# Reordering of the value projection, value masking and query transpose within the attention pipeline slot on the tensor and scalar engines

A Trainium2 kernel in raw Bass, reviewed for correctness before it was run.

## The reference

~~~python
import numpy as np
import jax
import jax.numpy as jnp
def _softmax(x, axis=-1):
    return jax.nn.softmax(x, axis=axis)
def _gelu(x):
    return jax.nn.gelu(x, approximate=True)
def _silu(x):
    return jax.nn.silu(x)
def _sigmoid(x):
    return jax.nn.sigmoid(x)
def _layernorm(x, axis=-1, eps=1e-05):
    m = jnp.mean(x, axis=axis, keepdims=True)
    v = jnp.var(x, axis=axis, keepdims=True)
    return (x - m) / jnp.sqrt(v + eps)
def _scatter_add(tgt, idx, src, axis=0):
    return tgt.at[idx].add(src)
def _segment_sum(src, seg, n):
    return jax.ops.segment_sum(src, seg, n)
kernel_name = 'mk_vit_tower_d1_tok_img1024_r4_c116bf'
def setup_inputs(seed: int=0):
    np.random.seed(seed)
    _w = jnp.asarray
    def _rec_inputs():
        import jax
        import jax.numpy as jnp
        _rk = jax.random.key(seed)
        x = -0.000222058 + 0.999998 * jax.random.normal(jax.random.fold_in(_rk, 1), (64, 3, 64, 64), jnp.float32)
        return x
    x = _rec_inputs()
    def _L0_tok_setup():
        import jax, jax.numpy as jnp
        import numpy as np
        IMG, PS, C, OUT = (64, 16, 3, 256)
        NP = IMG // PS
        IN_FEAT = C * PS * PS
        key = jax.random.key(seed)
        k1, k2, k3, k4 = jax.random.split(key, 4)
        x = jax.random.normal(k1, (128, C, IMG, IMG), dtype=jnp.float32)
        W = jax.random.normal(k2, (OUT, IN_FEAT), dtype=jnp.float32) / np.sqrt(IN_FEAT)
        b = jax.random.normal(k3, (OUT,), dtype=jnp.float32) * 0.01
        pos_emb = jax.random.normal(k4, (NP * NP, OUT), dtype=jnp.float32)
        return {'x': x, 'W': W, 'b': b, 'pos_emb': pos_emb}
    _L0_tok_all = _L0_tok_setup()
    _L0_tok_in = {k: v for k, v in _L0_tok_all.items() if k in ('W', 'b', 'pos_emb')}
    del _L0_tok_all
    def _L0_attn_setup():
        import jax, jax.numpy as jnp
        import numpy as np
        D_MODEL = 256
        N_HEADS = 16
        HEAD_DIM = D_MODEL // N_HEADS
        KV_LATENT = 64
        LN_EPS = 1e-05
        def apply_rope(x):
            b, h, t, d = x.shape
            half = d // 2
            pos = jnp.arange(t, dtype=x.dtype)[:, None]
            inv_freq = 1.0 / 10000.0 ** (jnp.arange(half, dtype=x.dtype) / half)
            angles = pos * inv_freq[None, :]
            sin = jnp.sin(angles)[None, None]
            cos = jnp.cos(angles)[None, None]
            x1, x2 = (x[..., :half], x[..., half:])
            return jnp.concatenate([x1 * cos - x2 * sin, x1 * sin + x2 * cos], axis=-1)
        key = jax.random.key(seed)
        ks = jax.random.split(key, 6)
        d, L = (D_MODEL, KV_LATENT)
        s = 1.0 / np.sqrt(d)
        sl = 1.0 / np.sqrt(L)
        return {'x': jax.random.normal(ks[0], (2, 512, d), dtype=jnp.float32), 'W_q': jax.random.uniform(ks[1], (d, d), jnp.float32, -s, s), 'W_dkv': jax.random.uniform(ks[2], (d, L), jnp.float32, -s, s), 'W_uk': jax.random.uniform(ks[3], (L, d), jnp.float32, -sl, sl), 'W_uv': jax.random.uniform(ks[4], (L, d), jnp.float32, -sl, sl), 'W_o': jax.random.uniform(ks[5], (d, d), jnp.float32, -s, s), 'ln_gamma': jnp.ones((L,), jnp.float32), 'ln_beta': jnp.zeros((L,), jnp.float32)}
    _L0_attn_all = _L0_attn_setup()
    _L0_attn_in = {k: v for k, v in _L0_attn_all.items() if k in ('W_q', 'W_dkv', 'W_uk', 'W_uv', 'W_o', 'ln_gamma', 'ln_beta')}
    del _L0_attn_all
    def _L0_ffn_setup():
        import jax, jax.numpy as jnp
        import numpy as np
        DIM = 256
        INTER = 256
        N_EXPERTS = 8
        TOPK = 2
        N_SHARED = 2
        key = jax.random.key(seed)
        ks = jax.random.split(key, 10)
        s = 0.02
        return {'x': jax.random.normal(ks[0], (4, 512, DIM), dtype=jnp.float32), 'gate_w': jax.random.normal(ks[1], (N_EXPERTS, DIM), dtype=jnp.float32) * s, 'gate_bias': jax.random.normal(ks[2], (N_EXPERTS,), dtype=jnp.float32) * s, 'w1': jax.random.normal(ks[3], (N_EXPERTS, INTER, DIM), dtype=jnp.float32) * s, 'w3': jax.random.normal(ks[4], (N_EXPERTS, INTER, DIM), dtype=jnp.float32) * s, 'w2': jax.random.normal(ks[5], (N_EXPERTS, DIM, INTER), dtype=jnp.float32) * s, 'sw1': jax.random.normal(ks[6], (N_SHARED * INTER, DIM), dtype=jnp.float32) * s, 'sw3': jax.random.normal(ks[7], (N_SHARED * INTER, DIM), dtype=jnp.float32) * s, 'sw2': jax.random.normal(ks[8], (DIM, N_SHARED * INTER), dtype=jnp.float32) * s}
    _L0_ffn_all = _L0_ffn_setup()
    _L0_ffn_in = {k: v for k, v in _L0_ffn_all.items() if k in ('gate_w', 'gate_bias', 'w1', 'w3', 'w2', 'sw1', 'sw3', 'sw2')}
    del _L0_ffn_all
    return {'x': x, 'L0_tok_W': _L0_tok_in['W'], 'L0_tok_b': _L0_tok_in['b'], 'L0_tok_pos_emb': _L0_tok_in['pos_emb'], 'L0_attn_W_q': _L0_attn_in['W_q'], 'L0_attn_W_dkv': _L0_attn_in['W_dkv'], 'L0_attn_W_uk': _L0_attn_in['W_uk'], 'L0_attn_W_uv': _L0_attn_in['W_uv'], 'L0_attn_W_o': _L0_attn_in['W_o'], 'L0_attn_ln_gamma': _L0_attn_in['ln_gamma'], 'L0_attn_ln_beta': _L0_attn_in['ln_beta'], 'L0_ffn_gate_w': _L0_ffn_in['gate_w'], 'L0_ffn_gate_bias': _L0_ffn_in['gate_bias'], 'L0_ffn_w1': _L0_ffn_in['w1'], 'L0_ffn_w3': _L0_ffn_in['w3'], 'L0_ffn_w2': _L0_ffn_in['w2'], 'L0_ffn_sw1': _L0_ffn_in['sw1'], 'L0_ffn_sw3': _L0_ffn_in['sw3'], 'L0_ffn_sw2': _L0_ffn_in['sw2']}
def reference(x, L0_tok_W, L0_tok_b, L0_tok_pos_emb, L0_attn_W_q, L0_attn_W_dkv, L0_attn_W_uk, L0_attn_W_uv, L0_attn_W_o, L0_attn_ln_gamma, L0_attn_ln_beta, L0_ffn_gate_w, L0_ffn_gate_bias, L0_ffn_w1, L0_ffn_w3, L0_ffn_w2, L0_ffn_sw1, L0_ffn_sw3, L0_ffn_sw2):
    import jax
    import jax.numpy as jnp
    def _L0_tok_ref(x, W, b, pos_emb):
        import jax, jax.numpy as jnp
        import numpy as np
        IMG, PS, C, OUT = (64, 16, 3, 256)
        NP = IMG // PS
        IN_FEAT = C * PS * PS
        B = x.shape[0]
        p = x.reshape(B, C, NP, PS, NP, PS).transpose(0, 1, 2, 4, 3, 5)
        p = p.transpose(0, 2, 3, 1, 4, 5)
        p = p.reshape(B, NP * NP, IN_FEAT)
        out = jnp.einsum('bnf,of->bno', p, W) + b + pos_emb
        return out
    def _L0_attn_ref(x, W_q, W_dkv, W_uk, W_uv, W_o, ln_gamma, ln_beta):
        import jax, jax.numpy as jnp
        import numpy as np
        D_MODEL = 256
        N_HEADS = 16
        HEAD_DIM = D_MODEL // N_HEADS
        KV_LATENT = 64
        LN_EPS = 1e-05
        def apply_rope(x):
            b, h, t, d = x.shape
            half = d // 2
            pos = jnp.arange(t, dtype=x.dtype)[:, None]
            inv_freq = 1.0 / 10000.0 ** (jnp.arange(half, dtype=x.dtype) / half)
            angles = pos * inv_freq[None, :]
            sin = jnp.sin(angles)[None, None]
            cos = jnp.cos(angles)[None, None]
            x1, x2 = (x[..., :half], x[..., half:])
            return jnp.concatenate([x1 * cos - x2 * sin, x1 * sin + x2 * cos], axis=-1)
        b, t, _ = x.shape
        q = (x @ W_q).reshape(b, t, N_HEADS, HEAD_DIM).transpose(0, 2, 1, 3)
        lat = x @ W_dkv
        mu = jnp.mean(lat, axis=-1, keepdims=True)
        var = jnp.mean(jnp.square(lat - mu), axis=-1, keepdims=True)
        lat = (lat - mu) * jax.lax.rsqrt(var + LN_EPS) * ln_gamma + ln_beta
        k = (lat @ W_uk).reshape(b, t, N_HEADS, HEAD_DIM).transpose(0, 2, 1, 3)
        v = (lat @ W_uv).reshape(b, t, N_HEADS, HEAD_DIM).transpose(0, 2, 1, 3)
        q = apply_rope(q)
        k = apply_rope(k)
        scores = jnp.einsum('bhqd,bhkd->bhqk', q, k) / jnp.sqrt(jnp.float32(HEAD_DIM))
        causal = jnp.tril(jnp.ones((t, t), dtype=bool))
        scores = jnp.where(causal[None, None], scores, -jnp.inf)
        attn = jax.nn.softmax(scores, axis=-1)
        out = jnp.einsum('bhqk,bhkd->bhqd', attn, v)
        out = out.transpose(0, 2, 1, 3).reshape(b, t, D_MODEL)
        return out @ W_o
    def _L0_ffn_ref(x, gate_w, gate_bias, w1, w3, w2, sw1, sw3, sw2):
        import jax, jax.numpy as jnp
        import numpy as np
        DIM = 256
        INTER = 256
        N_EXPERTS = 8
        TOPK = 2
        N_SHARED = 2
        shape = x.shape
        xt = x.reshape(-1, shape[-1])
        scores = jax.nn.softmax((xt @ gate_w.T).astype(jnp.float32), axis=-1)
        _, idx = jax.lax.top_k(scores + gate_bias, TOPK)
        weights = jnp.take_along_axis(scores, idx, axis=1).astype(x.dtype)
        y = jnp.zeros_like(xt)
        for e in range(N_EXPERTS):
            gate_e = jnp.sum(jnp.where(idx == e, weights, 0.0), axis=1)
            h = jax.nn.silu(xt @ w1[e].T) * (xt @ w3[e].T)
            y = y + gate_e[:, None] * (h @ w2[e].T)
        z = jax.nn.silu(xt @ sw1.T) * (xt @ sw3.T) @ sw2.T
        return (y + z).reshape(shape)
    h = _L0_tok_ref(x, L0_tok_W, L0_tok_b, L0_tok_pos_emb)
    h = h + _L0_attn_ref(_layernorm(h, axis=-1), L0_attn_W_q, L0_attn_W_dkv, L0_attn_W_uk, L0_attn_W_uv, L0_attn_W_o, L0_attn_ln_gamma, L0_attn_ln_beta)
    h = h + _L0_ffn_ref(_layernorm(h, axis=-1), L0_ffn_gate_w, L0_ffn_gate_bias, L0_ffn_w1, L0_ffn_w3, L0_ffn_w2, L0_ffn_sw1, L0_ffn_sw3, L0_ffn_sw2)
    return h
_drawn_inputs = setup_inputs
def setup_inputs(seed=0):
    import zlib
    import numpy as np
    out = dict(_drawn_inputs(seed))
    spreads = {'L0_attn_ln_gamma': (1.0, 0.6), 'L0_attn_ln_beta': (0.0, 0.337)}
    factors = {'L0_tok_b': 7.317,
     'L0_ffn_gate_w': 8.0,
     'L0_ffn_gate_bias': 8.0,
     'L0_ffn_w1': 8.0,
     'L0_ffn_w3': 8.0,
     'L0_ffn_w2': 8.0,
     'L0_ffn_sw1': 3.419,
     'L0_ffn_sw3': 3.392,
     'L0_ffn_sw2': 3.357}
    for name, (base, spread) in spreads.items():
        noise = np.random.default_rng([zlib.crc32(name.encode()), seed]).standard_normal(out[name].shape)
        drawn = base * np.exp(spread * noise) if base else spread * noise
        out[name] = jnp.asarray(drawn.astype(out[name].dtype))
    for name, factor in factors.items():
        out[name] = (out[name] * factor).astype(out[name].dtype)
    return out
~~~

## The kernel before

This version passed the check below.

Parts that the change does not touch are left out, as marked.

~~~python
from contextlib import ExitStack
import numpy as np
import concourse.bass as bass
from concourse import mybir
F32 = mybir.dt.float32
F32R = mybir.dt.float32r
I32 = mybir.dt.int32
ALU = mybir.AluOpType
ACT = mybir.ActivationFunctionType
AX = mybir.AxisListType
P = 128
IMAGES, CH, IMG, PS = 64, 3, 64, 16
NP = IMG // PS
T = NP * NP
D = 256
KD = D // P
FEAT = CH * PS * PS
KF = FEAT // P
HEADS, HD = 16, 16
HALF = 2
HPH = HEADS // HALF
LAT = 64
TOKENS = IMAGES * T
TILES = TOKENS // P
IPT = P // T
QG = 32
IPG = P // QG
GROUPS = IPT // IPG
E, INTER, TOPK = 8, 256, 2
KI = INTER // P
SINTER = 2 * INTER
KS = SINTER // P
SLOT_TILES = TOKENS * TOPK // P + E
EPS = 1e-5
RING = 4
BLOCKS = SLOT_TILES // RING
C_ID = 0
C_TRI = C_ID + P
C_ONE = C_TRI + P
C_CQ = C_ONE + P
C_SQ = C_CQ + HD
C_CK = C_SQ + HD
C_SK = C_CK + HD
C_CAUSAL = C_SK + HD
C_LT = C_CAUSAL + T
C_THR = C_LT + E * E
C_TILE = C_THR + E
C_MHALF = C_TILE + SLOT_TILES
C_HEAD = C_MHALF + 1
C_IOTA = C_HEAD + HPH
C_ROW = C_IOTA + P
C_PAD = C_ROW + TOPK * TILES
C_END = C_PAD + SLOT_TILES
R_POS = 0
R_B = R_POS + D
R_GAM = R_B + D
R_BET = R_GAM + LAT
R_BIAS = R_BET + LAT
R_END = R_BIAS + E
# ... lines 60 to 71 left out
def stages(i, c):
    return {name: tile(i, c + ahead) for name, ahead in (("project", 3), ("spread", 2), ("attend", 1), ("close", 0), ("gate", -1))
            if exists(tile(i, c + ahead)[0])}
def slots(engine, slot):
# ... lines 76 to 82 left out
def build(nc, xp, w_emb, w_qd, w_kv, w_o, w_gs, w_s2, w_e13, w_e2, rows, consts, out):
    ctx = ExitStack()
    with ctx:
        def sb(name, shape, dt=F32):
            return ctx.enter_context(nc.sbuf_tensor(name, shape, dt))
        def sem(name):
            return ctx.enter_context(nc.semaphore(name))
        bank = [ctx.enter_context(nc.psum_tensor(f"bank{i}", [P, 512], F32)) for i in range(8)]
        pj = [bank[0:2], bank[2:4]]
        at = [bank[4:6], bank[6:8]]
        xn_rows = nc.dram_tensor("xn_rows", (TOKENS, D), F32).ap()
        y_rows = nc.dram_tensor("y_rows", (TOKENS * TOPK + P * SLOT_TILES, D), F32).ap()
# ... lines 95 to 119 left out
        NB = HALF * IPT
# ... lines 121 to 130 left out
        G = TILES * E
# ... lines 132 to 144 left out
        with ExitStack() as first:
            def sb_first(name, shape):
                return first.enter_context(nc.sbuf_tensor(name, shape, F32))
# ... lines 148 to 160 left out
        NCH = TOPK * TILES
# ... lines 162 to 183 left out
        PAIRS = TILES // 2
# ... lines 185 to 217 left out
                sp.dma_start(we2[:, g, :], w_e2[g]).then_inc(s["ld_e"], 16)
                sp.wait_ge(s["xn2_ok"], g + 1)
                sp.dma_start(xn_rows[g * P:(g + 1) * P, :], xn2[g % 2][:]).then_inc(xn2_free[g % 2], 16)
            for r in range(RING):
                sp.wait_ge(sct[r], 16 * BLOCKS)
            y_tok = y_rows[0:TOKENS * TOPK, :].rearrange("(g p k) d -> p g k d", p=P, k=TOPK)
            for r in range(4):
                sp.dma_start(yg[r], y_tok[:, 2 * r:2 * r + 2]).then_inc(yg_in[r], 16)
            for g in range(0, TILES, 2):
                sp.wait_ge(s["f_ok"], g // 2 + 1)
                sp.dma_start(out[g * P:(g + 1) * P, :], acc[:, g, :]).then_inc(s["out_a"], 16)
            sp.wait_ge(s["out_a"], 16 * PAIRS)
            sp.wait_ge(s["out_b"], 16 * PAIRS)
        @block.gpsimd
        def _(pool):
            for u in (0, 1):
                nc.gpsimd.memset(qT[u][:, HALF * P:], 0.0).then_inc(s["padded"], 1)
                nc.gpsimd.memset(lat[u][:, LAT:], 0.0).then_inc(s["padded"], 1)
            for u in (0, 1):
                nc.gpsimd.memset(xn2[u][:, 0:1], 0.0).then_inc(xn2_free[u], 16)
            def rstd(u, g, src, tag):
                pool.wait_ge(s[tag + "_var"], g + 1)
                nc.gpsimd.tensor_tensor(st[u][:, src + 1:src + 2], st[u][:, src:src + 1], cst[:, C_MHALF:C_MHALF + 1],
                                        ALU.pow).then_inc(s[tag + "_rstd"], 1)
            def slot(i, c):
                now = stages(i, c)
                if "spread" in now:
                    k, uk, _ = now["spread"]
                    pool.wait_ge(s["qs_ok"], k + 1)
                    for j in (0, 1):
                        nc.gpsimd.tensor_tensor(heads(qr[uk][:])[:, :, j, :], heads(qc[uk][:])[:, :, j, :],
                                                heads(qs[uk][:])[:, :, 1 - j, :], ALU.add).then_inc(s["qr_ok"], 1)
                if "project" in now:
                    a, ua, _ = now["project"]
                    rstd(ua, a, 8, "h")
                if "close" in now:
                    o, uo, _ = now["close"]
                    rstd(uo, o, 32, "h2")
                if "project" in now:
                    rstd(ua, a, 20, "l")
            pool.wait_ge(s["ld_const"], 16)
            slots(pool, slot)
            for n, (w, high, low) in enumerate(weight_blocks()[:E]):
                pool.wait_ge(s["w_high"], n + 1)
                nc.gpsimd.tensor_tensor(low, w, high.bitcast(F32), ALU.subtract).then_inc(s["w_low"], 1)
            pool.wait_ge(s["tok_ok"], 1)
            for u in (0, 1):
                pool.wait_ge(xn2_free[u], 16 * (1 + TILES // 2))
            def gather(j):
                nc.gpsimd.indirect_dma_start(
                    out=xg[j % RING], out_offset=None, in_=xn_rows,
                    in_offset=bass.IndirectOffsetOnAxis(ap=tb[:, 1, j:j + 1], axis=0)).then_inc(gat[j % RING], 16)
            def scatter(j):
                pool.wait_ge(s["y_ok"], j + 1)
                nc.gpsimd.indirect_dma_start(
                    out=y_rows, out_offset=bass.IndirectOffsetOnAxis(ap=tb[:, 2, j:j + 1], axis=0),
                    in_=ye[j % RING], in_offset=None).then_inc(sct[j % RING], 16)
            for j in range(RING):
                gather(j)
            pool.wait_ge(s["row_ok"], 1)
            for j in range(SLOT_TILES):
                if j + RING < SLOT_TILES:
                    pool.wait_ge(s["xgT_ps"], j + 1)
                    gather(j + RING)
                if j >= RING - 1:
                    scatter(j - RING + 1)
            for j in range(SLOT_TILES - RING + 1, SLOT_TILES):
                scatter(j)
        @block.scalar
        def _(act):
            act.dma_start(wemb[:, 0:KF // 2], w_emb[:, 0:KF // 2 * D]).then_inc(s["ld_emb0"], 16)
            act.dma_start(cst[:], consts).then_inc(s["ld_const"], 16)
            act.dma_start(xt[1][:], xp[1]).then_inc(x_in[1], 16)
            def copy(dst, src, ready, at, done):
                act.wait_ge(s[ready], at)
                nc.scalar.copy(dst, src).then_inc(s[done], 1)
            def v_blocks(u, g, hds):
                if hds[0] == 0:
                    act.wait_ge(s["padded"], 4)
                    act.wait_ge(s["vT_ps"], g + 1)
                for hd in hds:
                    m = nc.scalar.activation(vxT[u][:, :, hd, :], pj[u][0][:, 0:D].rearrange("p (a k) -> p a k", k=T),
                                             ACT.Copy, scale=cst[:, C_HEAD + hd:C_HEAD + hd + 1])
                if hds[-1] == HPH - 1:
                    m.then_inc(s["vT_ok"], 1)
            def vx_round(u, g, r):
                copy(vx[u][:, 4 * r:4 * r + 4, :].rearrange("p a b -> p (a b)"), vx_bank(u, r)[:],
                     "vx_ps", 4 * g + r + 1, "vx_ok")
            def exp(u, g):
                act.wait_ge(s["s_sub"], g + 1)
                nc.scalar.activation(sc[u][:], sc[u][:], ACT.Exp).then_inc(s["s_exp"], 1)
            def pT_copy(u, g):
                copy(pT[u][:], at[u][1][:], "pT_ps", g + 1, "pT_ok")
            def oT_copy(u, g):
                copy(oT[u][:].rearrange("p (i q) -> p i q", q=T), at[u][1][:].rearrange("p (i q) -> p i q", q=QG)[:, :, 0:T],
                     "oT_ps", g + 1, "oT_ok")
            def slot(i, c):
                now = stages(i, c)
                if "attend" in now:
                    q, uq, _ = now["attend"]
                    vx_round(uq, q, 0)
                if "spread" in now:
                    k, uk, _ = now["spread"]
                    copy(latT[uk][:], pj[uk][1][0:LAT, 0:P], "latT_ps", k + 1, "latT_ok")
                if "attend" in now:
                    for r in range(1, 4):
                        vx_round(uq, q, r)
                if "close" in now:
                    o, uo, _ = now["close"]
                    oT_copy(uo, o)
                if c == TILES - 1:
                    shared_T(1)
                if "spread" in now:
                    v_blocks(uk, k, (0, 1))
                if "project" in now:
                    a, ua, _ = now["project"]
                    copy(xnT[ua][:], pj[ua][1][:, 0:D], "xnT_ps", a + 1, "xnT_ok")
                if "spread" in now:
                    v_blocks(uk, k, (2, 3))
                if c == TILES - 2:
                    shared_T(0)
                if "attend" in now:
                    exp(uq, q)
                if "spread" in now:
                    v_blocks(uk, k, (4, 5))
                if "attend" in now:
                    pT_copy(uq, q)
                if "spread" in now:
                    v_blocks(uk, k, (6, 7))
                if c in (TILES - 3, TILES - 2):
                    shared(c - (TILES - 3))
                if "spread" in now:
                    copy(qT[uk][:, 0:D], pj[uk][0][:, 0:D], "qT_ps", k + 1, "qT_ok")
                if "close" in now:
                    copy(gxT[uo][:], at[uo][1][:, 0:D], "xn2T_ps", o + 1, "xn2T_ok")
                    nc.scalar.copy(xn2T[:, o, :], at[uo][1][:, 0:D]).then_inc(s["xn2T_kept"], 1)
            def shared(g):
                act.wait_ge(s["sh_ps"], g + 1)
                nc.scalar.activation(th[g % 2][:], pj[g % 2][0][:], ACT.Tanh, scale=0.5).then_inc(s["sh_tanh"], 1)
            def shared_T(g):
                copy(hsT[g % 2][:], shared_banks(g)[0][:], "hsT_ps", g + 1, "hsT_ok")
            slots(act, slot)
            act.wait_ge(s["d_max"], 1)
            nc.scalar.activation(rt[:, 0, :], rt[:, 0, :], ACT.Exp).then_inc(s["d_exp"], 1)
            act.wait_ge(s["ld_e"], 32 * E)
            blocks = iter(weight_blocks())
            def high_part():
                w, high, _ = next(blocks)
                nc.scalar.copy(high, w).then_inc(s["w_high"], 1)
            for _ in range(4):
                high_part()
            shared(2)
            high_part()
            for g in range(3, TILES):
                shared(g)
                shared_T(g - 1)
                for _ in range(3 if g < 5 else 1 if g < 6 else 0):
                    high_part()
            shared_T(TILES - 1)
            def experts(it, first=False, last=False):
                for u in range(RING):
                    j, b = RING * it + u, u % 2
                    if first and u == 0:
                        copy(xgT[0][:, 0, :], bank[0][:, 0:D], "xgT_ps", 1, "xgT_hi")
                        copy(xgT[1][:, 0, :], bank[1][:, 0:D], "xgT_ps", 2, "xgT_hi")
                        tanh(0, 0)
                        copy(xgT[0][:, 0, :], bank[0][:, 0:D], "xgT_ps", 3, "xgT_hi")
                    if not (last and u == RING - 1):
                        tanh(j + 1, 1 - b)
                    if not (last and u >= RING - 3):
                        copy(xgT[1 - b][:, 0, :], bank[1 - b][:, 0:D], "xgT_ps", j + 4, "xgT_hi")
                    copy(ehT[b][:, 0, :], bank[4 + b][:, 0:INTER], "ehT_ps", j + 1, "ehT_hi")
                    if not (first and u == 0):
                        result(it, u - 1)
                if last:
                    result(it, RING - 1)
            def tanh(j, b):
                act.wait_ge(s["eh_ps"], j + 1)
                nc.scalar.activation(et[b], bank[2 + b][:, 0:INTER], ACT.Tanh, scale=0.5).then_inc(s["e_tanh"], 1)
            def result(it, u):
                j, b = RING * it + u, u % 2
                n = it if u >= 0 else it - 1
                if later(n):
                    act.wait_ge(sct[u % RING], 16 * n)
                copy(ye[u % RING], bank[6 + b][:, 0:D], "y_ps", j + 1, "y_ok")
            experts(0, first=True)
            experts(1)
            with act.Fori(2, BLOCKS - 1) as it:
                experts(it)
            experts(BLOCKS - 1, last=True)
            for g in range(1, TILES, 2):
                act.wait_ge(s["f_ok"], g // 2 + 1)
                act.dma_start(out[g * P:(g + 1) * P, :], acc[:, g, :]).then_inc(s["out_b"], 16)
        @block.vector
        def _(dve):
            dve.wait_ge(s["ld_const"], 16)
            dve.wait_ge(s["ld_row"], 16)
            nc.vector.tensor_tensor(posb[:], row[:, R_POS:R_POS + D], row[:, R_B:R_B + D], ALU.add).then_inc(s["posb_ok"], 1)
            def stats(u, g, src, col, ready, tag):
                dve.wait_ge(s["posb_ok"], 1)
                dve.wait_ge(s[ready], g + 1)
                nc.vector.bn_stats(st[u][:, col:col + 6], src).then_inc(s[tag + "_stat"], 1)
                dve.wait_ge(s["posb_ok"], 1)
                dve.wait_ge(s[tag + "_stat"], g + 1)
                nc.vector.bn_aggr(st[u][:, col + 6:col + 8], st[u][:, col:col + 6]).then_inc(s[tag + "_aggr"], 1)
                dve.wait_ge(s[tag + "_aggr"], g + 1)
                nc.vector.tensor_scalar(st[u][:, col + 8:col + 9], st[u][:, col + 7:col + 8], EPS, None,
                                        ALU.add).then_inc(s[tag + "_var"], 1)
            def normed(u, g, dst, src, col, tag, done):
                dve.wait_ge(s[tag + "_rstd"], g + 1)
                nc.vector.tensor_scalar(dst, src, st[u][:, col + 6:col + 7], st[u][:, col + 9:col + 10],
                                        ALU.subtract, ALU.mult).then_inc(s[done], 1)
            def embedded(u, g):
                dve.wait_ge(s["emb"], g + 1)
                nc.vector.tensor_tensor(acc[:, g, :], pj[u][0][:, 0:D], posb[:], ALU.add).then_inc(s["h_ok"], 1)
                stats(u, g, acc[:, g, :], 0, "h_ok", "h")
            def latent(u, g):
                normed(u, g, lat[u][:, 0:LAT], pj[u][0][:, D:D + LAT], 12, "l", "l_norm")
                dve.wait_ge(s["l_norm"], g + 1)
                nc.vector.tensor_tensor(latg[u][:], lat[u][:, 0:LAT], row[:, R_GAM:R_GAM + LAT], ALU.mult).then_inc(s["l_gam"], 1)
                dve.wait_ge(s["l_gam"], g + 1)
                nc.vector.tensor_tensor(lat[u][:, 0:LAT], latg[u][:], row[:, R_BET:R_BET + LAT], ALU.add).then_inc(s["lat_ok"], 1)
            def turn(u, ps, dst, col, ok):
                nc.vector.tensor_tensor(by_head(dst[u][:]), by_head(ps), bc(cst[:, col:col + HD], HEADS, 1),
                                        ALU.mult).then_inc(s[ok], 1)
            def turned(u, g, c, sn, r, tag):
                dve.wait_ge(s[tag + "s_ok"], g + 1)
                for j in (0, 1):
                    nc.vector.tensor_tensor(heads(r[u][:])[:, :, j, :], heads(c[u][:])[:, :, j, :],
                                            heads(sn[u][:])[:, :, 1 - j, :], ALU.add).then_inc(s[tag + "r_ok"], 1)
            def rope_q(u, g):
                turn(u, pj[u][0][:, 0:D], qc, C_CQ, "qc_ok")
                turn(u, pj[u][0][:, 0:D], qs, C_SQ, "qs_ok")
            def k_blocks(u, g, hf):
# ... lines 452 to 486 left out
            def slot(i, c):
                now = stages(i, c)
                if "close" in now:
                    o, uo, no = now["close"]
                    attended(uo, o)
                if "spread" in now:
                    k, uk, _ = now["spread"]
                    rope_q(uk, k)
                if "gate" in now:
                    p, up, _ = now["gate"]
                    logits(up, p)
                if "project" in now:
                    a, ua, _ = now["project"]
                    embedded(ua, a)
                if "attend" in now:
                    q, uq, _ = now["attend"]
                    masked(uq, q)
                if "project" in now:
                    normed(ua, a, xn[ua][:], acc[:, a, :], 0, "h", "xn_ok")
                if "attend" in now:
                    row_max(uq, q)
                if "spread" in now:
                    dve.wait_ge(s["k_ps"], k + 1)
                    turn(uk, pj[uk][1][:, 0:D], kc, C_CK, "kc_ok")
                if "attend" in now:
                    less_max(uq, q)
                if "spread" in now:
                    turn(uk, pj[uk][1][:, 0:D], ks, C_SK, "ks_ok")
                if "close" in now:
                    residual(uo, o)
                if "spread" in now:
                    turned(uk, k, kc, ks, kr, "k")
                if "close" in now:
                    stats(uo, o, acc[:, o, :], 24, "h2_ok", "h2")
                if "project" in now:
                    stats(ua, a, pj[ua][0][:, D:D + LAT], 12, "qlat", "l")
                if "attend" in now:
                    row_sum(uq, q)
                if "close" in now:
                    norm2(uo, o, no)
                if "spread" in now:
                    k_blocks(uk, k, 0)
                if "attend" in now:
                    row_factor(uq, q)
                if "project" in now:
                    latent(ua, a)
                if "spread" in now:
                    k_blocks(uk, k, 1)
                if c == TILES - 3:
                    shared(0)
# ... lines 537 to 678 left out
        def _(pe):
# ... lines 680 to 692 left out
                    pe.wait_ge(s["qT_ok"], g - 1)
                for k in range(KF):
                    if first and k == KF // 2:
                        pe.wait_ge(s["ld_emb1"], 16)
                    m = nc.tensor.matmul(pj[u][0][:, 0:D], xt[u][:, k, :], wemb[:, k, :], start=k == 0, stop=k == KF - 1)
                m.then_inc(s["emb"], 1)
                if first:
                    pe.wait_ge(s["ld_const"], 16)
                    pe.wait_ge(s["ld_qd"], 16)
                    pe.wait_ge(s["ld_kv"], 16)
                    pe.wait_ge(s["padded"], 4)
            def xn_t(u, g, n):
                pe.wait_ge(s["xn_ok"], g + 1)
                if later(n):
                    pe.wait_ge(s["kx_ok"], 2 * g - 2)
                transposed(pj[u][1], xn[u], KD, "xnT_ps")
            def q_latent(u, g):
                pe.wait_ge(s["xnT_ok"], g + 1)
                product(pj[u][0][:, 0:D + LAT], list(zip(blocks_of(xnT[u], KD), [wqd[:, k, :] for k in range(KD)])))\
                    .then_inc(s["qlat"], 1)
            def latent_t(u, g):
                pe.wait_ge(s["lat_ok"], g + 1)
                nc.tensor.transpose(pj[u][1][:, 0:P], lat[u][:], ident).then_inc(s["latT_ps"], 1)
            def keys(u, g):
                pe.wait_ge(s["latT_ok"], g + 1)
                product(pj[u][1][:, 0:D], [(latT[u][:], wkv[:, 0:D])]).then_inc(s["k_ps"], 1)
            def values_t(u, g):
                pe.wait_ge(s["qs_ok"], g + 1)
                for hf in range(HALF):
                    m = product(pj[u][0][:, hf * P:(hf + 1) * P], [(wkv[:, D + hf * P:D + (hf + 1) * P], latT[u][:])])
                m.then_inc(s["vT_ps"], 1)
            def k_t(u, g):
                pe.wait_ge(s["kr_ok"], 2 * (g + 1))
                transposed(pj[u][1], kr[u], HALF, "kT_ps")
            def q_t(u, g):
                pe.wait_ge(s["qr_ok"], 2 * (g + 1))
                pe.wait_ge(s["vT_ok"], g + 1)
                transposed(pj[u][0], qr[u], HALF, "qT_ps")
            def values(u, g, n, rounds):
                for r in rounds:
                    if r == 0 and later(n):
                        pe.wait_ge(s["xn2T_kept"], g - 1)
                    elif r == 1 and later(n):
                        pe.wait_ge(s["lg_ok"], g - 1)
                    elif r == 2:
                        pe.wait_ge(s["vx_ok"], 4 * g + 1)
                    elif r == 3:
                        pe.wait_ge(s["vx_ok"], 4 * g + 3)
                    for q in range(4):
                        m = nc.tensor.transpose(vx_bank(u, r)[:, q * P:(q + 1) * P],
                                                vxT[u][:, 4 * r + q].rearrange("p h k -> p (h k)"), ident)
                    m.then_inc(s["vx_ps"], 1)
            def by_image(b, queries, blocks):
                for hf in range(HALF):
                    for gr in range(GROUPS):
                        c = (hf * GROUPS + gr) * P
                        for n in range(IPG):
                            im = gr * IPG + n
                            m = nc.tensor.matmul(b[n * QG:(n + 1) * QG, c:c + P], queries(hf, im), blocks(hf * IPT + im),
                                                 start=True, stop=True, tile_position=(0, n * QG))
                return m
            def scores(u, g):
                pe.wait_ge(s["kx_ok"], 2 * (g + 1))
                pe.wait_ge(s["qT_ok"], g + 1)
                pe.wait_ge(s["vx_ok"], 4 * g + 2)
                by_image(at[u][0], lambda hf, im: qT[u][:, hf * P + im * T:hf * P + im * T + QG],
                         lambda n: kx[u][:, n].rearrange("p h k -> p (h k)")).then_inc(s["s_ps"], 1)
            def exps_t(u, g):
                pe.wait_ge(s["s_exp"], g + 1)
                pe.wait_ge(s["vx_ok"], 4 * g + 4)
                transposed(at[u][1], sc[u], GROUPS * HALF, "pT_ps")
            def attend(u, g):
                pe.wait_ge(s["pT_ok"], g + 1)
                by_image(at[u][0], lambda hf, im: pT[u][:, hf * GROUPS * P + im * QG:hf * GROUPS * P + (im + 1) * QG],
                         lambda n: vx[u][:, n, :]).then_inc(s["pv_ps"], 1)
            def attended_t(u, g):
                pe.wait_ge(s["on_ok"], g + 1)
                transposed(at[u][1], on[u], GROUPS * HALF, "oT_ps")
            def o_proj(u, g):
                pe.wait_ge(s["oT_ok"], g + 1)
                product(at[u][0][:, 0:D], list(zip(blocks_of(oT[u], KD), [wo[:, k, :] for k in range(KD)]))).then_inc(s["o_ps"], 1)
            def xn2_t(u, g):
                pe.wait_ge(s["xn2_ok"], g + 1)
                transposed(at[u][1], xn2[u], KD, "xn2T_ps")
            def gate(u, g):
                pe.wait_ge(s["xn2T_ok"], g + 1)
                product(at[u][0][:, 0:P], list(zip(blocks_of(gxT[u], KD), [wgs[:, k, 0:P] for k in range(KD)]))).then_inc(s["g_ps"], 1)
            def slot(i, c):
                now = stages(i, c)
                if "project" in now:
                    a, ua, na = now["project"]
                    embed(ua, a, na, c == -3)
                if "gate" in now:
                    p, up, _ = now["gate"]
                    gate(up, p)
                if c == TILES:
                    shared_up(2, 1)
                if "attend" in now:
                    q, uq, nq = now["attend"]
                    values(uq, q, nq, (0, ))
                if "spread" in now:
                    k, uk, _ = now["spread"]
                    latent_t(uk, k)
                if "attend" in now:
                    values(uq, q, nq, (1, 2))
                    scores(uq, q)
                    values(uq, q, nq, (3,))
                if "spread" in now:
                    keys(uk, k)
                if "close" in now:
                    o, uo, _ = now["close"]
                    attended_t(uo, o)
                if "spread" in now:
                    values_t(uk, k)
                if "project" in now:
                    xn_t(ua, a, na)
                if c == TILES - 2:
                    shared_t(0)
                if c == TILES - 1:
                    shared_t(1)
                if "close" in now:
                    o_proj(uo, o)
                if c in (TILES - 3, TILES - 2):
                    shared_up(c - (TILES - 3), 0)
                if c == TILES - 1:
                    shared_down(1)
                    shared_up(2, 0)
                if "project" in now:
                    q_latent(ua, a)
                if "attend" in now:
                    exps_t(uq, q)
                if "spread" in now:
                    k_t(uk, k)
                if c in (TILES - 3, TILES - 2):
                    shared_up(c - (TILES - 3), 1)
                if "attend" in now:
                    attend(uq, q)
                if "spread" in now:
                    q_t(uk, k)
                if "close" in now:
                    xn2_t(uo, o)
                if c == TILES - 2:
                    shared_down(0)
                if c == -1:
                    pe.wait_ge(s["ld_o"], 16)
                    pe.wait_ge(s["ld_s"], 32)
            def shared_up(g, n):
                u = g % 2
                if n == 0:
                    pe.wait_ge(s["xn2T_kept"], g + 1)
                    if g < 2:
                        pe.wait_ge(s["qT_ok"], TILES - 1 + g)
                        pe.wait_ge(s["kx_ok"], 2 * (TILES - 1 + g))
                    elif g < 4:
                        pe.wait_ge(s["acc_ok"], g - 1)
                    else:
                        pe.wait_ge(s["sh_ok"], g - 1)
                m = product(pj[u][n][:], [(xn2T[:, g, k * P:(k + 1) * P], wgs[:, k, E + n * SINTER:E + (n + 1) * SINTER])
                                          for k in range(KD)])
                if n == 1:
                    m.then_inc(s["sh_ps"], 1)
            def shared_t(g):
                pe.wait_ge(s["sh_ok"], g + 1)
                if 2 <= g < 4:
                    pe.wait_ge(s["lg_ok"], TILES - 3 + g)
                elif g >= 4:
                    pe.wait_ge(s["hsT_ok"], g - 1)
                transposed(shared_banks(g)[0], hs[g % 2], KS, "hsT_ps")
            def shared_down(g):
                pe.wait_ge(s["hsT_ok"], g + 1)
                if g > 2:
                    pe.wait_ge(s["acc_ok"], g)
                product(shared_banks(g)[1][:, 0:D], [(hsT[g % 2][:, k * P:(k + 1) * P], ws2[:, k, :]) for k in range(KS)])\
                    .then_inc(s["z_ps"], 1)
            pe.wait_ge(s["ld_emb0"], 16)
            slots(pe, slot)
            def shared_up2(g):
                shared_up(g, 0)
                shared_up(g, 1)
            shared_up2(3)
            pe.wait_ge(s["route"], 13)
            product(bank[7][:, 0:G], [(cst[:, C_TRI:C_TRI + P], rt[:, 5, :])])
            product(bank[7][:, G:2 * G], [(cst[:, C_ONE:C_ONE + P], rt[:, 5, :])]).then_inc(s["cnt_ps"], 1)
            shared_t(2)
            shared_up2(4)
            shared_down(2)
            shared_t(3)
            shared_up2(5)
            pe.wait_ge(s["lanes"], 3)
            for ch in range(NCH):
                if ch % 4 == 0:
                    pe.wait_ge(s["lanes"], 4 + ch // 4)
                m = nc.tensor.matmul(bank[7][:, 256:256 + 4 * SLOT_TILES], lane1[ch // 4][:, ch % 4, :],
                                     what[:, ch * 2 * SLOT_TILES:(ch + 2) * 2 * SLOT_TILES], start=ch == 0, stop=ch == NCH - 1)
            m.then_inc(s["tab_ps"], 1)
            shared_down(3)
            shared_t(4)
            for g in range(6, TILES):
                shared_up2(g)
                shared_down(g - 2)
                shared_t(g - 1)
            shared_down(TILES - 2)
            shared_t(TILES - 1)
            def gathered(t, u):
                pe.wait_ge(gat[u % RING], t * (16 // RING) + 16 * (1 + u // RING))
                transposed(bank[u % 2], xg[u % RING], KD, "xgT_ps")
            expert_reg = [pe.alloc_register(f"expert{n}") for n in range(RING + 2)]
            def experts_of(t, first, last):
                lo, hi = 0 if first else -1, RING if last else RING + 1
                regs = expert_reg[0:hi - lo]
                pe.load(regs, ti[0:1, t + lo:t + hi] if isinstance(t, int) else ti[0:1, bass.ds(t + lo, hi - lo)])
                return {u: pe.snap(r, min_val=0, max_val=E - 1) for u, r in zip(range(lo, hi), regs)}
            def of_expert(e, high, low, n):
                blocks = [[w[:, e, k * n:(k + 1) * n] for k in range(KD)] for w in (high, low)]
                return [(0, k, blocks[0][k]) for k in range(KD)] + [(0, k, blocks[1][k]) for k in range(KD)] \
                    + [(1, k, blocks[0][k]) for k in range(KD)]
            def split_product(dst, x, weights):
                return product(dst, [(x[:, part, k * P:(k + 1) * P], w) for part, k, w in weights])
            def up_weights(e):
                return of_expert(e, we13h, we13l, 2 * INTER)
            def down_weights(e):
                return of_expert(e, we2h, we2l, D)
            def up(t, u, weights):
                j, b = t + u, u % 2
                pe.wait_ge(s["xgT_ok"], j + 1)
                split_product(bank[2 + b][:], xgT[b], weights).then_inc(s["eh_ps"], 1)
            def hidden(t, u):
                pe.wait_ge(s["eh_ok"], t + u + 1)
                transposed(bank[4 + u % 2], eh[u % 2], KI, "ehT_ps")
            def down(t, u, weights):
                j, b = t + u, u % 2
                pe.wait_ge(s["ehT_ok"], j + 1)
                split_product(bank[6 + b][:, 0:D], ehT[b], weights).then_inc(s["y_ps"], 1)
            def experts(t, first=False, last=False):
                if first:
                    gathered(0, 0)
                    gathered(0, 1)
                    shared_down(TILES - 1)
                    pe.wait_ge(s["w_low"], E)
                    pe.wait_ge(s["w_low2"], len(weight_blocks()) - E)
                    pe.wait_ge(s["et_ok"], 1)
                of = experts_of(t, first, last)
                if first:
                    up(0, 0, up_weights(of[0]))
# ... lines 937 to 985 left out
def kernel(x, L0_tok_W, L0_tok_b, L0_tok_pos_emb, L0_attn_W_q, L0_attn_W_dkv, L0_attn_W_uk, L0_attn_W_uv, L0_attn_W_o,
# ... lines 987 to 991 left out
    def blocks(w, k):
        w = a(w)
        return np.ascontiguousarray(w.reshape(k, P, -1).transpose(1, 0, 2).reshape(P, -1))
    def spread(v):
        return np.broadcast_to(a(v)[None, :], (P, a(v).shape[0]))
    xs = a(x).reshape(TILES, IPT, CH, NP, PS, NP, PS).transpose(0, 2, 4, 6, 1, 3, 5).reshape(TILES, KF, P, P)
    ins = {
# ... lines 999 to 1007 left out
        "rows": np.ascontiguousarray(np.concatenate(
            [np.tile(a(L0_tok_pos_emb), (IPT, 1)), spread(L0_tok_b), spread(L0_attn_ln_gamma), spread(L0_attn_ln_beta),
             spread(L0_ffn_gate_bias)], 1)),
        "consts": constants(),
    }
    nc = bacc.Bacc("TRN2", target_bir_lowering=False, num_devices=1)
    args = [nc.dram_tensor(n, v.shape, mybir.dt.from_np(v.dtype), kind="ExternalInput").ap() for n, v in ins.items()]
    args.append(nc.dram_tensor("out", (TOKENS, D), F32, kind="ExternalOutput").ap())
# ... lines 1016 to 1019 left out
~~~

## The change

The change evens out the scalar engine's load inside one pipeline slot. The transposed value projection `values_t` is issued earlier on the tensor engine, before the scores of the tile ahead. The eight masked value blocks can then be built earlier on the scalar engine, in groups of four, two and two, which takes them out of the stretch between the exponentials and the copy of their transpose. The query transpose moves ahead of the attention product, because its inputs should be ready sooner.

~~~diff
--- before.py
+++ after.py
@@ -319,32 +319,32 @@
                 if "spread" in now:
                     k, uk, _ = now["spread"]
                     copy(latT[uk][:], pj[uk][1][0:LAT, 0:P], "latT_ps", k + 1, "latT_ok")
                 if "attend" in now:
-                    for r in range(1, 4):
-                        vx_round(uq, q, r)
+                    vx_round(uq, q, 1)
+                    vx_round(uq, q, 2)
+                if "spread" in now:
+                    v_blocks(uk, k, (0, 1, 2, 3))
+                if "attend" in now:
+                    vx_round(uq, q, 3)
                 if "close" in now:
                     o, uo, _ = now["close"]
                     oT_copy(uo, o)
                 if c == TILES - 1:
                     shared_T(1)
                 if "spread" in now:
-                    v_blocks(uk, k, (0, 1))
+                    v_blocks(uk, k, (4, 5))
                 if "project" in now:
                     a, ua, _ = now["project"]
                     copy(xnT[ua][:], pj[ua][1][:, 0:D], "xnT_ps", a + 1, "xnT_ok")
                 if "spread" in now:
-                    v_blocks(uk, k, (2, 3))
+                    v_blocks(uk, k, (6, 7))
                 if c == TILES - 2:
                     shared_T(0)
                 if "attend" in now:
                     exp(uq, q)
-                if "spread" in now:
-                    v_blocks(uk, k, (4, 5))
                 if "attend" in now:
                     pT_copy(uq, q)
-                if "spread" in now:
-                    v_blocks(uk, k, (6, 7))
                 if c in (TILES - 3, TILES - 2):
                     shared(c - (TILES - 3))
                 if "spread" in now:
                     copy(qT[uk][:, 0:D], pj[uk][0][:, 0:D], "qT_ps", k + 1, "qT_ok")
@@ -794,17 +794,18 @@
                     k, uk, _ = now["spread"]
                     latent_t(uk, k)
                 if "attend" in now:
                     values(uq, q, nq, (1, 2))
+                if "spread" in now:
+                    values_t(uk, k)
+                if "attend" in now:
                     scores(uq, q)
                     values(uq, q, nq, (3,))
                 if "spread" in now:
                     keys(uk, k)
                 if "close" in now:
                     o, uo, _ = now["close"]
                     attended_t(uo, o)
-                if "spread" in now:
-                    values_t(uk, k)
                 if "project" in now:
                     xn_t(ua, a, na)
                 if c == TILES - 2:
                     shared_t(0)
@@ -824,12 +825,12 @@
                 if "spread" in now:
                     k_t(uk, k)
                 if c in (TILES - 3, TILES - 2):
                     shared_up(c - (TILES - 3), 1)
+                if "spread" in now:
+                    q_t(uk, k)
                 if "attend" in now:
                     attend(uq, q)
-                if "spread" in now:
-                    q_t(uk, k)
                 if "close" in now:
                     xn2_t(uo, o)
                 if c == TILES - 2:
                     shared_down(0)
~~~

## The check

The check is the build for the chip, then a run in the instruction-level simulator with its race detector on. The run must end, and the outputs must be finite and agree with the reference within bounds. The ways it can end:

A. it passes
B. a data race: two accesses to the same memory (SBUF, PSUM or DRAM) that nothing orders, a PSUM bank conflict among them
C. a semaphore race: a wait that different increments can meet, or an increment or clear that is not ordered with a wait and can change what the wait sees
D. deadlock or hang: instructions wait on each other for ever, whether the build finds the cycle, the simulator stops, or the run times out
E. NaN or inf turns up in an output or on the way
F. wrong values: finite, but they differ from the reference by more than the check allows
G. a read of memory that was never written or still holds another tile's data, or an access out of bounds
H. the build refuses the kernel: no space, an operand or instruction that the hardware rules do not allow, or a check of the builder such as low-precision accumulation
I. the chip stops the program with an error

## The review, before the run

With TILES = 8, slot c handles project c+3, spread k = c+2, attend q = c+1, close c and gate c−1. The change only moves instructions. No wait is added or removed, so each moved instruction must be checked for orderings it used to inherit from its position.

**`latT` (least trusted place).**
- The writer is ScalarE: `copy(latT[uk][:], pj[uk][1][0:LAT, 0:P], "latT_ps", k + 1, "latT_ok")`.
- The readers are two PE functions. `keys` begins with `pe.wait_ge(s["latT_ok"], g + 1)`. `values_t` begins only with `pe.wait_ge(s["qs_ok"], g + 1)`, and its moving operand is `latT[u][:]`.
- Before the change, `keys(uk, k)` came first on PE, so its wait also covered `values_t`. Now `values_t` follows `values(uq, q, nq, (1, 2))`, and `keys` comes after `scores`.

Other waits might still give the order, so each was traced:
- `latent_t(k)` runs earlier on PE, but it only produces the PSUM source. The ScalarE copy comes after it.
- Round 2 of `values` waits `vx_ok` at 4q+1, which is `vx_round(uq, q, 0)`. ScalarE issues that before the `latT` copy, so it proves nothing about the copy. A wait for 4q+2 would have covered it, but that wait sits in `scores`, now behind `values_t`.
- Round 1 of `values` waits `lg_ok` at q−1, and round 0 waits `xn2T_kept` at q−1. Both concern tile q−2.
- The visible wait in `embed` is `qT_ok` at a−1 = q+1, which is tile q's query copy from the previous slot.
- `qs_ok` comes from `rope_q` on VectorE, near the start of its slot. It reads the query projection in `pj[u][0]` and does not depend on `latT`.

Nothing therefore orders the ScalarE write of `latT[k%2]` before the PE read in `values_t`. This holds for all eight tiles.

The first case is c = −2, k = 0, with no attend stage. PE issues `embed(1)`, `latent_t(0)`, then `values_t(0)`. After `lat_ok`, VectorE runs two 256-column PSUM multiplies, roughly 0.8 µs by the VectorE cost table. PE and ScalarE need one transpose and one 128-column copy, roughly 0.5–0.6 µs plus semaphore delays. The copy may land in time, so values could come out right by luck. If it does not, tiles 0 and 1 read unwritten bytes and later tiles read tile k−2's latent. A race detector needs no unlucky timing to report the pair.

**PSUM `pj[u][0]`.** `values_t` overwrites the queries after `qs_ok`. The `qc` multiply, `qs` multiply and latent normalisation are earlier on VectorE, so this is safe. `q_t` still waits `vT_ok` before overwriting the values.

**`pj[u][1]`.** `keys` still waits `latT_ok` before overwriting the transposed latent. Safe.

**`vxT[u]`.** `v_blocks(k)` rewrites what `values(k−2)` read. ScalarE waited `vx_ps` at 4(k−2)+4 in the previous slot. Safe.

**Semaphore counts.** `v_blocks` groups (0–3), (4,5), (6,7) still wait once, when `hds[0] == 0`, and increment `vT_ok` once, when the last is 7. `vx_ok` still rises four times per tile in round order.

**Deadlock.**
- ScalarE now needs `vT_ps` before round 3. PE issues `values_t` before `scores` and round 3, and `scores` needs only rounds 0 and 1, which precede `v_blocks`.
- `q_t` before `attend` needs `vT_ok`. Its last group follows the `xnT` copy, whose `xn_t` is earlier on PE. No cycle.
- At c = 5, `shared_up(…, 1)` still precedes `q_t`, and ScalarE's `shared` still precedes the `qT` copy; at c = 6 there is no spread stage.

**`at` banks.** The order of `values`, `scores`, `exps_t` and `attend` among themselves is unchanged. Shapes, dtypes and numerics are untouched.

Chances: A 3%, B 88%, C 1%, D 2%, E 2%, F 2%, G 2%, H 0%, I 0%.

Forecast: B.

## The result

The version failed with a data race.

~~~text
RaceCondition: Single-core race (core 0)
WRITE(latT0) without proper synchronization with prior op READ(latT0) which is PE instruction #19, but this WRITE is only synchronized with PE instructions through #17.
Prior Instruction I-1699 :  PE Matmult out=[dt.float32@bank0_set+128:[[512, 128], [1, 128]]] in=[dt.float32@latT0_set:[[128, 64], [1, 128]], dt.float32@wkv_set+384:[[512, 64], [1, 128]]] start_tensor_calc=True stop_tensor_calc=True tile_size=(64, 128) tile_position=(0, 0)  update:S[vT_ps]++1
Current Instruction I-420 : ACT TensorCopy wait:S[latT_ps]>=1 out=[dt.float32@latT0_set:[[128, 64], [1, 128]]] in=[dt.float32@bank1_set:[[512, 64], [1, 128]]]  update:S[latT_ok]++1
~~~

## The repair

A later version passed the same check. Against the failing version:

~~~diff
--- before.py
+++ after.py
@@ -707,26 +707,26 @@
                     pe.wait_ge(s["kx_ok"], 2 * g - 2)
                 transposed(pj[u][1], xn[u], KD, "xnT_ps")
             def q_latent(u, g):
                 pe.wait_ge(s["xnT_ok"], g + 1)
                 product(pj[u][0][:, 0:D + LAT], list(zip(blocks_of(xnT[u], KD), [wqd[:, k, :] for k in range(KD)])))\
                     .then_inc(s["qlat"], 1)
             def latent_t(u, g):
                 pe.wait_ge(s["lat_ok"], g + 1)
                 nc.tensor.transpose(pj[u][1][:, 0:P], lat[u][:], ident).then_inc(s["latT_ps"], 1)
-            def keys(u, g):
+            def values_t(u, g):
                 pe.wait_ge(s["latT_ok"], g + 1)
-                product(pj[u][1][:, 0:D], [(latT[u][:], wkv[:, 0:D])]).then_inc(s["k_ps"], 1)
-            def values_t(u, g):
                 pe.wait_ge(s["qs_ok"], g + 1)
                 for hf in range(HALF):
                     m = product(pj[u][0][:, hf * P:(hf + 1) * P], [(wkv[:, D + hf * P:D + (hf + 1) * P], latT[u][:])])
                 m.then_inc(s["vT_ps"], 1)
+            def keys(u, g):
+                product(pj[u][1][:, 0:D], [(latT[u][:], wkv[:, 0:D])]).then_inc(s["k_ps"], 1)
             def k_t(u, g):
                 pe.wait_ge(s["kr_ok"], 2 * (g + 1))
                 transposed(pj[u][1], kr[u], HALF, "kT_ps")
             def q_t(u, g):
                 pe.wait_ge(s["qr_ok"], 2 * (g + 1))
                 pe.wait_ge(s["vT_ok"], g + 1)
                 transposed(pj[u][0], qr[u], HALF, "qT_ps")
             def values(u, g, n, rounds):
                 for r in rounds:
~~~

## Which parts matter

Each of these was run through the same check:

- only the part of the repair at lines 724 to 724 (from `def k_t(u, g):`) of the failing version: failed with a data race ("PsumBankConflict: PSUM bank conflict (core 0): Activation READ(bank1) and the earlier PE WRITE(bank1) both use PSUM bank 1, partitions 0-31, and nothing orders them: the earlier instruction is PE instruction #20 and engine Activation is only synchronized with PE instructions through #17. Two engines may not access one 2048-byte PSUM bank within the same 32-partition quadrant at the same time, reads included and whether or not their bytes overlap (here partitions 0-127 on PE and 0-63 on Activation): the bank is one single-ported RAM per partition and the ")

## Why

**The fault.** `latT` is written by ScalarE in `copy(latT[uk][:], pj[uk][1][0:LAT, 0:P], "latT_ps", k + 1, "latT_ok")`. PE reads it in `keys` and in `values_t`. In the failing version only `keys` waits for that copy, with `pe.wait_ge(s["latT_ok"], g + 1)`. `values_t` waits only for `qs_ok`, which VectorE raises in `rope_q` from the query projection in `pj[u][0]` and which says nothing about `latT`.

Before the change `keys(uk, k)` stood ahead of `values_t(uk, k)` on PE, so its wait covered both. The change puts `values_t` ahead of `scores` and `keys`, and the inherited wait is gone. The wait in `scores`, `pe.wait_ge(s["vx_ok"], 4 * g + 2)`, would imply the copy when a tile is being attended. It too now comes after `values_t`.

**The message, counted out.** The count assumes one PE instruction per block in `product` and `transposed`, whose definitions are left out above.
- Slot c = −3 issues `embed(0)` with 6 matmuls, since KF = 768/128 = 6. It then issues 2 transposes in `xn_t` and 2 products in `q_latent`, which makes 10.
- Slot c = −2 issues `embed(1)` with 6 more, then `latent_t(0)`, which is #17. `values_t(0)` is #18 and #19, and `keys(0)` is #20.

The reported reader has `wkv_set+384`, which is D + 1·P for `hf` = 1, and it updates `vT_ps`. It is therefore the second matmul of `values_t(0)`, #19. The reported writer waits `latT_ps>=1`, so it is tile 0's copy, ordered only after `latent_t(0)`, #17. Nothing places #18 or #19 after the copy.

The checker names the read as the prior operation. In that run PE's read came ahead of the copy it needed, so the missing read-after-write order shows up as a write against an earlier read.

**The repair.** The line that cures the fault is `pe.wait_ge(s["latT_ok"], g + 1)`, now at the head of `values_t`. `latT_ok` rises once per tile, so g + 1 means exactly tile g's copy. This is a real ordering and does not merely silence the check.

`keys` loses its own wait and stays safe. Both calls sit under the same `"spread"` condition, and `values_t` is now earlier on PE in every such slot. The swapped order of the two `def` blocks has no effect, because only call order reaches the engine.

The regrouped `v_blocks`, the moved `vx_round` calls and the earlier `q_t` remain unchanged in the passing version. They have nothing to do with the fault.

**The partial run.** Only the wait-free `keys` was inserted ahead of `k_t`. That later definition replaces the earlier one, and `values_t` still lacks the wait, so in the code shown PE never waits for `latT_ok`.

The failure then named a conflict on bank 1 between PE #20 and a ScalarE read of partitions 0-63. By the count, #20 is `keys(0)`, and the read fits the `latT` copy with LAT = 64. This shows that the wait also guards `pj[u][1]`: it must stand ahead of both PE functions. In the failing version `keys` still had the wait, so only `latT` was exposed.

**Not settled.** Adding the wait to `values_t` while leaving it in `keys` should serve equally well, but it was not run. The evidence shows tile 0 only; that later tiles have the same gap follows from the visible code, not from a run. It also does not show which values the early read returned.

## On a chip

The fault could do harm on a chip: `values_t` may stream a `latT` buffer that ScalarE has not yet filled, giving wrong values for tiles 0 and 1, or tile k−2's latent for a later tile, depending on timing. This rests on the code and on the Trainium skill's architecture page, which says that engines run in parallel, synchronise only through semaphores, and that unsynchronised access to one memory is a real hazard; no chip run is shown.

## The review in hindsight

The review was right in letter, buffer and first tile. The deciding step was to list what each PE function waits for and ask what `values_t` had inherited: "Before the change, `keys(uk, k)` came first on PE, so its wait also covered `values_t`." It then closed off the substitutes, above all the `vx_ok` 4q+2 wait, which "sits in `scores`, now behind `values_t`".

One weak spot is the estimate behind the hedged timing aside, "The copy may land in time, so values could come out right by luck." It compared VectorE's two multiplies with PE's transpose plus the copy as if both chains started at `lat_ok`. On PE, `embed(1)` stands ahead of `latent_t(0)`, so `qs_ok` can already be up when the transpose issues, and `values_t` then follows it directly. The run names the read as the prior operation, so the copy did not land first. The forecast did not depend on this estimate.

## What to carry to other kernels

When an instruction is moved earlier on an engine, list the waits that stood before it in the old order and check that each one that guards what it reads or overwrites is still before it in the new one, or is implied by one that is. A function that reads a buffer another engine writes, without its own wait for that write, is leaning on a wait elsewhere. When a wait is moved to the new first user, check everything it guarded: here the same `latT_ok` protected both the SBUF copy and the PSUM bank that `keys` overwrites, and a version without it on PE failed on the bank.
